# A change to a kernel

A Trainium2 kernel in Tile for eight cores. Each change is traced through the code before it is run; then its result is given, and at the end why.

## The inputs

From the reference program:

~~~python
kernel_name = 'mk_xattn_ffn_d1_seqx_r4_1576ee'
_drawn_inputs = setup_float32
def setup_float32(seed: int=0):
    np.random.seed(seed)
    _w = jnp.asarray
    def _rec_inputs():
        import jax
        import jax.numpy as jnp
        _rk = jax.random.key(0)
        x = 7.22e-05 + 1 * jax.random.normal(jax.random.fold_in(_rk, 1), (32, 128, 512), jnp.float32)
        _lenS = 128 - jax.random.randint(jax.random.fold_in(_rk, 7), (32,), 0, max(1, 128 // 4) + 1, jnp.int32)
        _lenS2 = 128 - jax.random.randint(jax.random.fold_in(_rk, 8), (32,), 0, max(1, 128 // 4) + 1, jnp.int32)
        _ctx_2048P = jax.random.normal(jax.random.fold_in(_rk, 11), (32, 16, 512), jnp.float32)
        _ctx_2048c = jax.random.dirichlet(jax.random.fold_in(_rk, 511), 0.3 * jnp.ones((16,), jnp.float32), (32, 128))
        _ctx_2048t = jnp.einsum('bsk,bkd->bsd', _ctx_2048c, _ctx_2048P)
        _ctx_2048t = _ctx_2048t * jax.lax.rsqrt(jnp.mean(jnp.square(_ctx_2048t)) + 1e-12) * 0.953939
        ctx_2048 = 4.13588e-05 + 0.999923 * (_ctx_2048t + 0.3 * jax.random.normal(jax.random.fold_in(_rk, 611), (32, 128, 512), jnp.float32))
        return (x, ctx_2048)
    x, ctx_2048 = _rec_inputs()
    def _L0_xattn_setup():
        import jax, jax.numpy as jnp
        import numpy as np
        N_HEAD = 8
        key = jax.random.key(0)
        k1, k2, k3 = jax.random.split(key, 3)
        b, d, m = (4, 256, 512)
        c, n = (256, 512)
        q = jax.random.normal(k1, (b, d, m), dtype=jnp.float32)
        k = jax.random.normal(k2, (d // d * b, d, n), dtype=jnp.float32).reshape(b, d, n)
        v = jax.random.normal(k3, (b, c, n), dtype=jnp.float32)
        return {'q': q, 'k': k, 'v': v}
    _L0_xattn_all = _L0_xattn_setup()
    _L0_xattn_in = {k: v for k, v in _L0_xattn_all.items() if k in ()}
    del _L0_xattn_all
    def _L0_ffn_setup():
        import jax, jax.numpy as jnp
        import numpy as np
        DIM = 512
        HIDDEN = 2048
        NUM_EXPERTS = 2
        BATCH, SEQ = (4, 256)
        key = jax.random.key(0)
        k1, k2, k3, k4 = jax.random.split(key, 4)
        x = jax.random.normal(k1, (BATCH, SEQ, DIM), dtype=jnp.float32)
        w_router = jax.random.normal(k2, (NUM_EXPERTS, DIM), dtype=jnp.float32) * (1.0 / np.sqrt(DIM))
        w_fc = jax.random.normal(k3, (NUM_EXPERTS, HIDDEN, DIM), dtype=jnp.float32) * (1.0 / np.sqrt(DIM))
        w_proj = jax.random.normal(k4, (NUM_EXPERTS, DIM, HIDDEN), dtype=jnp.float32) * (1.0 / np.sqrt(HIDDEN))
        return {'x': x, 'w_router': w_router, 'w_fc': w_fc, 'w_proj': w_proj}
    _L0_ffn_all = _L0_ffn_setup()
    _L0_ffn_in = {k: v for k, v in _L0_ffn_all.items() if k in ('w_router', 'w_fc', 'w_proj')}
    del _L0_ffn_all
    return {'x': x, 'ctx_2048': ctx_2048, 'L0_ffn_w_router': _L0_ffn_in['w_router'], 'L0_ffn_w_fc': _L0_ffn_in['w_fc'], 'L0_ffn_w_proj': _L0_ffn_in['w_proj']}
def setup_float32(seed=0):
    import zlib
    import numpy as np
    out = dict(_drawn_inputs(seed))
    spreads = {}
    factors = {}
    for name, (base, spread) in spreads.items():
        noise = np.random.default_rng([zlib.crc32(name.encode()), seed]).standard_normal(out[name].shape)
        drawn = base * np.exp(spread * noise) if base else spread * noise
        out[name] = jnp.asarray(drawn.astype(out[name].dtype))
    for name, factor in factors.items():
        out[name] = (out[name] * factor).astype(out[name].dtype)
    return out
def setup_inputs():
    return {k: jnp.asarray(v).astype(jnp.bfloat16) for k, v in setup_float32(0).items()}
~~~

## The kernel

This version passes the check below.

~~~python
from concourse import mybir
import concourse.bass as bass
BF = mybir.dt.bfloat16
F32 = mybir.dt.float32
I32 = mybir.dt.int32
A = mybir.AluOpType
AF = mybir.ActivationFunctionType
AX = mybir.AxisListType
GROUPS = [list(range(8))]
EPS = 1e-5
NB = 4
def input_shard_spec():
    h8 = ("core_a", "core_b", "hbm")
    return {
        "x": (h8, None, None),
        "ctx_2048": (h8, None, None),
        "L0_ffn_w_fc": (None, h8, None),
        "L0_ffn_w_proj": (None, None, h8),
    }
def kernel(tc, ins, outs):
    nc = tc.nc
    x, ctx = ins["x"], ins["ctx_2048"]
    wr, wfc, wpj = ins["L0_ffn_w_router"], ins["L0_ffn_w_fc"], ins["L0_ffn_w_proj"]
    out = outs[0]
    with (
        tc.sbuf_pool(name="const", bufs=1) as cp,
        tc.sbuf_pool(name="work", bufs=2) as wk,
        tc.sbuf_pool(name="epool", bufs=4) as ep,
        tc.psum_pool(name="ps_s", bufs=1) as ps_s,
        tc.psum_pool(name="ps_uz", bufs=1) as ps_uz,
        tc.psum_pool(name="ps_f", bufs=2) as ps_f,
    ):
        xn = cp.tile([128, NB, 512], BF, name="xn")
        cn = cp.tile([128, NB, 512], BF, name="cn")
        nc.sync.dma_start(out=cn[:, 0, :], in_=ctx[0])
        nc.scalar.dma_start(out=xn[:, 0, :], in_=x[0])
        nc.sync.dma_start(out=cn[:, 1:4, :], in_=ctx[1:4].rearrange("b s d -> s b d"))
        nc.scalar.dma_start(out=xn[:, 1:4, :], in_=x[1:4].rearrange("b s d -> s b d"))
        wfn = cp.tile([128, 2, 2, 512], BF, name="wfn")
        wpn = cp.tile([128, 2, 4, 256], BF, name="wpn")
        for e in range(2):
            nc.sync.dma_start(out=wfn[:, e], in_=wfc[e].rearrange("(a p) d -> p a d", p=128))
        for e in range(2):
            nc.sync.dma_start(out=wpn[:, e], in_=wpj[e].rearrange("(c p) h -> p c h", p=128))
        wrb = cp.tile([128, 2, 512], BF, name="wrb")
        nc.sync.dma_start(out=wrb[:], in_=wr[:, :].unsqueeze(0).broadcast_to([128, 2, 512]))
        ident = cp.tile([128, 128], BF, name="ident")
        nc.gpsimd.memset(ident[:], 1.0)
        nc.gpsimd.affine_select(out=ident[:], in_=ident[:], compare_op=A.is_equal, fill=0.0,
                                base=0, pattern=[[-1, 128]], channel_multiplier=1)
        pidx = cp.tile([128, 1], I32, name="pidx")
        nc.gpsimd.iota(pidx[:], pattern=[[0, 1]], base=0, channel_multiplier=1)
        pbit = cp.tile([128, 1], I32, name="pbit")
        nc.vector.tensor_scalar(pbit[:], pidx[:], 16, None, op0=A.bitwise_and)
        pbf = cp.tile([128, 1], F32, name="pbf")
        nc.vector.tensor_copy(pbf[:], pbit[:])
        mE = cp.tile([128, 1], F32, name="mE")
        mO = cp.tile([128, 1], F32, name="mO")
        nc.vector.tensor_scalar(mE[:], pbf[:], -1.0 / 16, 1.0, op0=A.mult, op1=A.add)
        nc.vector.tensor_scalar(mO[:], pbf[:], 1.0 / 16, None, op0=A.mult)
        mhalf = cp.tile([128, 1], F32, name="mhalf")
        nc.gpsimd.memset(mhalf[:], -0.5)
        vT = cp.tile([128, NB, 4, 8, 17], BF, name="vT")
        nc.gpsimd.memset(vT[:, :, :, :, 16:17], 1.0)
        tri = cp.tile([128, 128], BF, name="tri")
        nc.gpsimd.memset(tri[:], 1.0)
        nc.gpsimd.affine_select(out=tri[:], in_=tri[:], compare_op=A.is_ge, fill=0.0,
                                base=0, pattern=[[1, 128]], channel_multiplier=-1)
        ones = cp.tile([128, 128], BF, name="ones")
        nc.gpsimd.memset(ones[:], 1.0)
        colid = cp.tile([128, 128], F32, name="colid")
        nc.gpsimd.iota(colid[:], pattern=[[1, 128]], base=1, channel_multiplier=0, allow_small_or_imprecise_dtypes=True)
        tp1 = cp.tile([128, 1], F32, name="tp1")
        nc.vector.tensor_copy(tp1[:], pidx[:])
        tm = cp.tile([128, 1], F32, name="tm")
        nc.vector.tensor_scalar(tm[:], tp1[:], -1.0, 128.0, op0=A.mult, op1=A.add)
        nc.vector.tensor_scalar(tp1[:], tp1[:], 1.0, None, op0=A.add)
        zTs = [cp.tile([128, 4, 129], BF, name=f"zT{i}") for i in range(2)]
        for zt in zTs:
            nc.gpsimd.memset(zt[:, :, 0:1], 0.0)
        q = cp.tile([128, NB, 512], BF, name="q")
        kEO = cp.tile([128, NB, 2, 512], BF, name="kEO")
        def stats(src, tag):
            st = wk.tile([128, 6], F32, name="st" + tag)
            mv = wk.tile([128, 2], F32, name="mv" + tag)
            ve = wk.tile([128, 1], F32, name="ve" + tag)
            rs = wk.tile([128, 1], F32, name="rs" + tag)
            nc.vector.bn_stats(out=st[:], in_=src)
            nc.vector.bn_aggr(out=mv[:], in_=st[:])
            nc.vector.tensor_scalar(ve[:], mv[:, 1:2], EPS, None, op0=A.add)
            nc.gpsimd.tensor_tensor(rs[:], ve[:], mhalf[:], op=A.pow)
            return mv, rs
        def prep(b):
            mv, rs = stats(xn[:, b, :], "1")
            nc.vector.tensor_scalar(q[:, b, :], xn[:, b, :], mv[:, 0:1], rs[:, 0:1], op0=A.subtract, op1=A.mult)
            nc.vector.tensor_scalar(kEO[:, b, 0, :], cn[:, b, :], mE[:, 0:1], None, op0=A.mult)
            nc.vector.tensor_scalar(kEO[:, b, 1, :], cn[:, b, :], mO[:, 0:1], None, op0=A.mult)
            vt = ps_f.tile([128, 4, 8, 16], BF, name="vt", tag="f")
            for i in range(4):
                nc.tensor.transpose(vt[:, i].rearrange("p h c -> p (h c)"), cn[:, b, 128 * i:128 * i + 128], ident[:])
            nc.vector.tensor_copy(vT[:, b, :, :, 0:16].rearrange("p i h c -> p (i h) c"), vt[:].rearrange("p i h c -> p (i h) c"))
        wmine = cp.tile([128, 4, 1024], BF, name="wmine")
        wev = [cp.tile([128, 8, 1024], BF, name=f"wev{i}") for i in range(4)]
        def weights():
            k = 0
            for part in range(4):
                e = part % 2
                for half in range(2):
                    pt = ps_f.tile([128, 512], BF, name="wt", tag="f")
                    for s in range(4):
                        t = half * 4 + s
                        if part < 2:
                            dc, a = t // 2, t % 2
                            src = wfn[:, e, a, 128 * dc:128 * dc + 128]
                        else:
                            a, dc = t // 4, t % 4
                            src = wpn[:, e, dc, 128 * a:128 * a + 128]
                        nc.tensor.transpose(pt[:, 128 * s:128 * s + 128], src, ident[:])
                    nc.vector.tensor_copy(wmine[:, part, 512 * half:512 * half + 512], pt[:])
        def fcT(e, hid, dc):
            r, a = hid // 2, hid % 2
            return wev[e][:, r, dc * 256 + a * 128:dc * 256 + a * 128 + 128]
        def pjT(e, hid, dc):
            r, a = hid // 2, hid % 2
            return wev[2 + e][:, r, a * 512 + dc * 128:a * 512 + dc * 128 + 128]
        pvt = {}
        rT = {}
        def qk_exp(banks, which):
            n = len(banks)
            S = ps_s.tile([128, 3 if which == 0 else 2, 512], F32, name=f"S{which}")
            for k, (b, par, i, g) in enumerate(banks):
                nc.tensor.matmul(S[:, k, :], lhsT=kEO[32 * g:32 * g + 32, b, par, 128 * i:128 * i + 128],
                                 rhs=q[32 * g:32 * g + 32, b, :], start=True, stop=True)
            e = ep.tile([128, 3 if which == 0 else 2, 512], BF, name=f"e{which}")
            nc.scalar.activation(e[:, 0:n, :], S[:, 0:n, :], AF.Exp, scale=0.25)
            return e
        def pv(banks, e):
            for k, (b, par, i, g) in enumerate(banks):
                first, last = (i, g) == (0, 0), (i, g) == (3, 3)
                if first:
                    pvt[0] = ps_uz.tile([128, 4, 4, 17], F32, name="pv")
                acc = pvt[0]
                for mt in range(4):
                    nc.tensor.matmul(acc[:, mt, g, :], lhsT=e[:, k, 128 * mt:128 * mt + 128], rhs=vT[:, b, i, 2 * g + par, :],
                                     start=first and mt == 0, stop=last and mt == 3, skip_group_check=True)
                if last:
                    if par == 0:
                        rT[b] = wk.tile([128, 4, 4, 2, 16], BF, name="rT")
                    rz = wk.tile([128, 16], F32, name="rz")
                    nc.vector.reciprocal(rz[:].rearrange("p (m g) -> p m g", m=4), acc[:, :, :, 16])
                    nc.vector.tensor_tensor(rT[b][:, :, :, par, :].rearrange("p m g c -> p (m g) c"), acc[:, :, :, 0:16].rearrange("p m g c -> p (m g) c"),
                                            rz[:].unsqueeze(2).broadcast_to([128, 16, 16]), op=A.mult)
        wdc = cp.tile([128, 512], F32, name="wdc")
        def router_setup():
            nc.vector.tensor_tensor(wdc[:], wrb[:, 1, :], wrb[:, 0, :], op=A.subtract)
            sm = wk.tile([128, 1], F32, name="sm")
            nc.vector.reduce_sum(sm[:], wdc[:], axis=AX.X)
            nc.vector.tensor_scalar(sm[:], sm[:], 1.0 / 512, None, op0=A.mult)
            nc.vector.tensor_scalar(wdc[:], wdc[:], sm[:, 0:1], None, op0=A.subtract)
        def ffn(b):
            rp = ps_f.tile([128, 4, 128], BF, name="rp", tag="f")
            for mt in range(4):
                nc.tensor.transpose(rp[:, mt, :], rT[b][:, mt].rearrange("p g r c -> p (g r c)"), ident[:])
            x1 = wk.tile([128, 512], F32, name="x1")
            nc.vector.tensor_tensor(x1[:], rp[:].rearrange("p a b -> p (a b)"), xn[:, b, :], op=A.add)
            yield
            mv, rs = stats(x1[:], "2")
            z = wk.tile([128, 512], BF, name="z")
            nc.vector.tensor_scalar(z[:], x1[:], mv[:, 0:1], rs[:, 0:1], op0=A.subtract, op1=A.mult)
            junk = wk.tile([128, 512], F32, name="junk")
            d0 = wk.tile([128, 1], F32, name="d0")
            nc.vector.scalar_tensor_tensor(junk[:], x1[:], rs[:, 0:1], wdc[:], op0=A.mult, op1=A.mult, accum_out=d0[:])
            e1 = wk.tile([128, 1], F32, name="e1")
            nc.vector.tensor_scalar(e1[:], d0[:], 0.0, None, op0=A.is_gt)
            e1b = wk.tile([128, 1], BF, name="e1b")
            nc.vector.tensor_copy(e1b[:], e1[:])
            base = wk.tile([128, 1], F32, name="base")
            nc.vector.scalar_tensor_tensor(base[:], e1[:], tm[:, 0:1], tp1[:], op0=A.mult, op1=A.add)
            cs = ps_f.tile([128, 2], F32, name="cs", tag="f")
            nc.tensor.matmul(cs[:, 0:1], lhsT=tri[:], rhs=e1b[:], start=True, stop=True)
            nc.tensor.matmul(cs[:, 1:2], lhsT=ones[:], rhs=e1b[:], start=True, stop=True)
            nI = wk.tile([1, 2], I32, name="nI")
            nc.vector.tensor_scalar(nI[:, 0:1], cs[0:1, 1:2], -1.0, 129.0, op0=A.mult, op1=A.add)
            nc.vector.tensor_scalar(nI[:, 1:2], cs[0:1, 1:2], 1.0, None, op0=A.max)
            slot = wk.tile([128, 1], F32, name="slot")
            nc.vector.tensor_tensor(slot[:], base[:], cs[:, 0:1], op=A.subtract)
            P = wk.tile([128, 128], BF, name="P")
            nc.vector.tensor_scalar(P[:], colid[:], slot[:, 0:1], None, op0=A.is_equal)
            r0, r1 = nc.tensor.shape_register(4 + 2 * (b % 2)), nc.tensor.shape_register(5 + 2 * (b % 2))
            N0 = nc.tensor.value_load(nI[0:1, 0:1], min_val=1, max_val=129)
            N1 = nc.tensor.value_load(nI[0:1, 1:2], min_val=1, max_val=128)
            nc.tensor.move_shape([r0, r1], [[(1, N0)], [(-1, N1)]])
            zp = ps_f.tile([128, 4, 128], F32, name="zp", tag="f")
            for dc in range(4):
                nc.tensor.matmul(zp[:, dc, :], lhsT=z[:, 128 * dc:128 * dc + 128], rhs=P[:], start=True, stop=True)
            zT = zTs[b % 2]
            nc.vector.tensor_copy(zT[:, :, 1:129], zp[:])
            yield
            pp = ps_f.tile([128, 128], BF, name="pp", tag="f")
            nc.tensor.transpose(pp[:], P[:], ident[:])
            PT = wk.tile([128, 128], BF, name="PT")
            nc.vector.tensor_copy(PT[:], pp[:])
            nab = wk.tile([128, 1], F32, name="nab")
            nc.vector.tensor_scalar(nab[:], d0[:], -1.0, None, op0=A.mult)
            nc.vector.tensor_tensor(nab[:], nab[:], d0[:], op=A.min)
            pe = wk.tile([128, 1], F32, name="pe")
            nc.scalar.activation(pe[:], nab[:], AF.Exp)
            nc.vector.tensor_scalar(pe[:], pe[:], 1.0, None, op0=A.add)
            pw = wk.tile([128, 1], F32, name="pw")
            nc.vector.reciprocal(pw[:], pe[:])
            def dyn(ap):
                return [(1, ap[:, ::-1].shape_from_register(r1)), (0, ap.shape_from_register(r0))]
            aT = wk.tile([128, 16, 129], BF, name="aT")
            for h0 in range(0, 16, 3):
                nh = min(3, 16 - h0)
                h = ps_f.tile([128, 3, 129], F32, name="h", tag="f")
                for hh in range(nh):
                    for e, o in dyn(h[:, hh, :]):
                        for dc in range(4):
                            nc.tensor.matmul(o, lhsT=fcT(e, h0 + hh, dc), rhs=dyn(zT[:, dc, :])[1 - e][1], start=(dc == 0), stop=(dc == 3))
                hf = h[:, 0:nh, :].rearrange("p a b -> p (a b)")
                rl = wk.tile([128, 387], BF, name="rl")
                nc.scalar.activation(rl[:, 0:nh * 129], hf, AF.Relu, scale=0.5)
                lk = wk.tile([128, 387], BF, name="lk")
                nc.vector.scalar_tensor_tensor(lk[:, 0:nh * 129], hf, 0.5, rl[:, 0:nh * 129], op0=A.mult, op1=A.add)
                nc.vector.tensor_tensor(aT[:, h0:h0 + nh, :].rearrange("p a b -> p (a b)"), lk[:, 0:nh * 129], lk[:, 0:nh * 129], op=A.mult)
                yield
            yT = wk.tile([128, 4, 129], BF, name="yT")
            for dp in range(2):
                y = ps_f.tile([128, 2, 129], F32, name="y", tag="f")
                for dd in range(2):
                    for e, o in dyn(y[:, dd, :]):
                        for hid in range(16):
                            nc.tensor.matmul(o, lhsT=pjT(e, hid, 2 * dp + dd), rhs=dyn(aT[:, hid, :])[1 - e][1], start=(hid == 0), stop=(hid == 15))
                    yield
                nc.vector.tensor_copy(yT[:, 2 * dp:2 * dp + 2, :], y[:])
            ys = ps_f.tile([128, 4, 128], BF, name="ys", tag="f")
            for dc in range(4):
                nc.tensor.transpose(ys[:, dc, :], yT[:, dc, 1:129], ident[:])
            yb = wk.tile([128, 512], BF, name="yb")
            nc.vector.tensor_copy(yb[:], ys[:].rearrange("p a b -> p (a b)"))
            o = ps_f.tile([128, 512], F32, name="o", tag="f")
            nc.tensor.matmul(o[:], lhsT=PT[:], rhs=yb[:], start=True, stop=True)
            x2 = wk.tile([128, 512], BF, name="x2")
            nc.vector.scalar_tensor_tensor(x2[:], o[:], pw[:, 0:1], x1[:], op0=A.mult, op1=A.add)
            yield
            gath = wk.tile([128, 8, 512], BF, name="gath")
            with tc.collective(replica_groups=GROUPS, shared_outs=[gath[:]], sems=1) as cc:
                cc.remote_dma_broadcast_einops(gath[:], x2[:], remote_sem=cc.sems[0], repeat="R p f -> S p R f")
                cc.wait_inc(cc.sems[0], 16, acquire=[gath[:]])
            nc.sync.dma_start(out=out.rearrange("(r b) s d -> b s r d", b=NB)[b], in_=gath[:])
        prep(0)
        router_setup()
        gens = []
        def pump(n):
            for _ in range(n):
                if gens:
                    try:
                        next(gens[0])
                    except StopIteration:
                        gens.pop(0)
        seq = [(b, par, i, g) for b in range(NB) for par in range(2) for i in range(4) for g in range(4)]
        tiles = []
        p = 0
        while p < len(seq):
            n = min(3 if len(tiles) % 2 == 0 else 2, len(seq) - p)
            tiles.append(seq[p:p + n])
            p += n
        pend = []
        prepped = 0
        for t, banks in enumerate(tiles):
            e = qk_exp(banks, t % 2)
            pend.append((banks, e))
            if t == 0:
                weights()
                with tc.collective(replica_groups=GROUPS, shared_outs=[w[:] for w in wev], sems=4) as cc:
                    for w in range(4):
                        cc.remote_dma_broadcast_einops(wev[w][:], wmine[:, w, :], remote_sem=cc.sems[w], repeat="R p f -> S p R f")
                    for w in range(4):
                        cc.wait_inc(cc.sems[w], 16, acquire=[wev[w][:]])
            b, par, i, g = banks[-1]
            if prepped == b and (par, i) >= (1, 0) and b + 1 < NB:
                prep(b + 1)
                prepped = b + 1
            if len(pend) > 2:
                bk, ee = pend.pop(0)
                pv(bk, ee)
                if bk[-1][1:] == (1, 3, 3) or any(k[1:] == (1, 3, 3) for k in bk):
                    gens.append(ffn(bk[0][0]))
            pump(1)
        while pend:
            bk, ee = pend.pop(0)
            pv(bk, ee)
            if any(k[1:] == (1, 3, 3) for k in bk):
                gens.append(ffn(bk[0][0]))
            pump(1)
        while gens:
            pump(1)
~~~

## The check

Each version is built for the chip and then run in the instruction-level simulator with its race detector on. The run must end, and the outputs must be finite and agree with the reference within bounds. A version can fail by a data race, a semaphore race, a deadlock, NaN or inf, wrong values, a read of memory that it has not written, or a refusal by the build. The simulator fills memory that was never written with NaN and refuses most reads of bytes that still belong to an earlier tile. Tile gives a tile its slot at its first write; tiles of one tag take their slots in the order in which the code first writes them, while other ready work may be reordered; a deadlock over slots is found when the kernel is built.

## Change 1, to the kernel above

~~~diff
--- before.py
+++ after.py
@@ -9,6 +9,7 @@
 GROUPS = [list(range(8))]
 EPS = 1e-5
 NB = 4
+ET = mybir.EngineType
 def input_shard_spec():
     h8 = ("core_a", "core_b", "hbm")
     return {
@@ -32,17 +33,19 @@
     ):
         xn = cp.tile([128, NB, 512], BF, name="xn")
         cn = cp.tile([128, NB, 512], BF, name="cn")
-        nc.sync.dma_start(out=cn[:, 0, :], in_=ctx[0])
-        nc.scalar.dma_start(out=xn[:, 0, :], in_=x[0])
-        nc.sync.dma_start(out=cn[:, 1:4, :], in_=ctx[1:4].rearrange("b s d -> s b d"))
-        nc.scalar.dma_start(out=xn[:, 1:4, :], in_=x[1:4].rearrange("b s d -> s b d"))
+        nc.sync.dma_start(out=xn[:, 0, :], in_=x[0])
+        nc.scalar.dma_start(out=cn[:, 0, :], in_=ctx[0])
+        warm = cp.tile([128, 1], F32, name="warm")
+        nc.vector.memset(warm[:], 0.0)
+        wrb = cp.tile([128, 2, 512], BF, name="wrb")
         wfn = cp.tile([128, 2, 2, 512], BF, name="wfn")
         wpn = cp.tile([128, 2, 4, 256], BF, name="wpn")
         for e in range(2):
             nc.sync.dma_start(out=wfn[:, e], in_=wfc[e].rearrange("(a p) d -> p a d", p=128))
         for e in range(2):
             nc.sync.dma_start(out=wpn[:, e], in_=wpj[e].rearrange("(c p) h -> p c h", p=128))
-        wrb = cp.tile([128, 2, 512], BF, name="wrb")
+        nc.sync.dma_start(out=xn[:, 1:4, :], in_=x[1:4].rearrange("b s d -> s b d"))
+        nc.sync.dma_start(out=cn[:, 1:4, :], in_=ctx[1:4].rearrange("b s d -> s b d"))
         nc.sync.dma_start(out=wrb[:], in_=wr[:, :].unsqueeze(0).broadcast_to([128, 2, 512]))
         ident = cp.tile([128, 128], BF, name="ident")
         nc.gpsimd.memset(ident[:], 1.0)
@@ -78,6 +81,13 @@
         zTs = [cp.tile([128, 4, 129], BF, name=f"zT{i}") for i in range(2)]
         for zt in zTs:
             nc.gpsimd.memset(zt[:, :, 0:1], 0.0)
+        nc.scalar.activation(warm[:], warm[:], AF.Exp)
+        held = [0]
+        def falloc(shape, dt, name):
+            held[0] += 1
+            return ps_f.tile(shape, dt, name=name, tag="f")
+        def ffree():
+            held[0] -= 1
         q = cp.tile([128, NB, 512], BF, name="q")
         kEO = cp.tile([128, NB, 2, 512], BF, name="kEO")
         def stats(src, tag):
@@ -92,21 +102,25 @@
             return mv, rs
         def prep(b):
             mv, rs = stats(xn[:, b, :], "1")
-            nc.vector.tensor_scalar(q[:, b, :], xn[:, b, :], mv[:, 0:1], rs[:, 0:1], op0=A.subtract, op1=A.mult)
             nc.vector.tensor_scalar(kEO[:, b, 0, :], cn[:, b, :], mE[:, 0:1], None, op0=A.mult)
             nc.vector.tensor_scalar(kEO[:, b, 1, :], cn[:, b, :], mO[:, 0:1], None, op0=A.mult)
-            vt = ps_f.tile([128, 4, 8, 16], BF, name="vt", tag="f")
+            yield 0, 700, 1
+            nc.vector.tensor_scalar(q[:, b, :], xn[:, b, :], mv[:, 0:1], rs[:, 0:1], op0=A.subtract, op1=A.mult)
+            vt = falloc([128, 4, 8, 16], BF, "vt")
             for i in range(4):
                 nc.tensor.transpose(vt[:, i].rearrange("p h c -> p (h c)"), cn[:, b, 128 * i:128 * i + 128], ident[:])
+            yield 300, 300
             nc.vector.tensor_copy(vT[:, b, :, :, 0:16].rearrange("p i h c -> p (i h) c"), vt[:].rearrange("p i h c -> p (i h) c"))
+            ffree()
+            yield 0, 0
         wmine = cp.tile([128, 4, 1024], BF, name="wmine")
         wev = [cp.tile([128, 8, 1024], BF, name=f"wev{i}") for i in range(4)]
         def weights():
-            k = 0
             for part in range(4):
                 e = part % 2
                 for half in range(2):
-                    pt = ps_f.tile([128, 512], BF, name="wt", tag="f")
+                    yield 0, 0, 1
+                    pt = falloc([128, 512], BF, "wt")
                     for s in range(4):
                         t = half * 4 + s
                         if part < 2:
@@ -116,7 +130,22 @@
                             a, dc = t // 4, t % 4
                             src = wpn[:, e, dc, 128 * a:128 * a + 128]
                         nc.tensor.transpose(pt[:, 128 * s:128 * s + 128], src, ident[:])
+                    yield 300, 300
                     nc.vector.tensor_copy(wmine[:, part, 512 * half:512 * half + 512], pt[:])
+                    ffree()
+            with tc.collective(replica_groups=GROUPS, shared_outs=[w[:] for w in wev], sems=4) as cc:
+                for w in range(4):
+                    cc.remote_dma_broadcast_einops(wev[w][:], wmine[:, w, :], remote_sem=cc.sems[w], repeat="R p f -> S p R f")
+                for w in range(4):
+                    cc.wait_inc(cc.sems[w], 16, acquire=[wev[w][:]])
+            yield 0, 2000
+            nc.vector.tensor_tensor(wdc[:], wrb[:, 1, :], wrb[:, 0, :], op=A.subtract)
+            sm = wk.tile([128, 1], F32, name="sm")
+            nc.vector.reduce_sum(sm[:], wdc[:], axis=AX.X)
+            nc.vector.tensor_scalar(sm[:], sm[:], 1.0 / 512, None, op0=A.mult)
+            nc.vector.tensor_scalar(wdc[:], wdc[:], sm[:, 0:1], None, op0=A.subtract)
+            yield 0, 0
+        wdc = cp.tile([128, 512], F32, name="wdc")
         def fcT(e, hid, dc):
             r, a = hid // 2, hid % 2
             return wev[e][:, r, dc * 256 + a * 128:dc * 256 + a * 128 + 128]
@@ -150,115 +179,118 @@
                     nc.vector.reciprocal(rz[:].rearrange("p (m g) -> p m g", m=4), acc[:, :, :, 16])
                     nc.vector.tensor_tensor(rT[b][:, :, :, par, :].rearrange("p m g c -> p (m g) c"), acc[:, :, :, 0:16].rearrange("p m g c -> p (m g) c"),
                                             rz[:].unsqueeze(2).broadcast_to([128, 16, 16]), op=A.mult)
-        wdc = cp.tile([128, 512], F32, name="wdc")
-        def router_setup():
-            nc.vector.tensor_tensor(wdc[:], wrb[:, 1, :], wrb[:, 0, :], op=A.subtract)
-            sm = wk.tile([128, 1], F32, name="sm")
-            nc.vector.reduce_sum(sm[:], wdc[:], axis=AX.X)
-            nc.vector.tensor_scalar(sm[:], sm[:], 1.0 / 512, None, op0=A.mult)
-            nc.vector.tensor_scalar(wdc[:], wdc[:], sm[:, 0:1], None, op0=A.subtract)
         def ffn(b):
-            rp = ps_f.tile([128, 4, 128], BF, name="rp", tag="f")
+            yield 0, 700, 1
+            rp = falloc([128, 4, 128], BF, "rp")
             for mt in range(4):
                 nc.tensor.transpose(rp[:, mt, :], rT[b][:, mt].rearrange("p g r c -> p (g r c)"), ident[:])
+            yield 300, 200
             x1 = wk.tile([128, 512], F32, name="x1")
             nc.vector.tensor_tensor(x1[:], rp[:].rearrange("p a b -> p (a b)"), xn[:, b, :], op=A.add)
-            yield
+            ffree()
+            junk = wk.tile([128, 512], BF, name="junk")
+            d0 = wk.tile([128, 1], F32, name="d0")
+            nc.vector.scalar_tensor_tensor(junk[:], x1[:], 1.0, wdc[:], op0=A.mult, op1=A.mult, accum_out=d0[:])
+            e1 = wk.tile([128, 1], BF, name="e1")
+            nc.vector.tensor_scalar(e1[:], d0[:], 0.0, None, op0=A.is_gt)
             mv, rs = stats(x1[:], "2")
-            z = wk.tile([128, 512], BF, name="z")
-            nc.vector.tensor_scalar(z[:], x1[:], mv[:, 0:1], rs[:, 0:1], op0=A.subtract, op1=A.mult)
-            junk = wk.tile([128, 512], F32, name="junk")
-            d0 = wk.tile([128, 1], F32, name="d0")
-            nc.vector.scalar_tensor_tensor(junk[:], x1[:], rs[:, 0:1], wdc[:], op0=A.mult, op1=A.mult, accum_out=d0[:])
-            e1 = wk.tile([128, 1], F32, name="e1")
-            nc.vector.tensor_scalar(e1[:], d0[:], 0.0, None, op0=A.is_gt)
-            e1b = wk.tile([128, 1], BF, name="e1b")
-            nc.vector.tensor_copy(e1b[:], e1[:])
             base = wk.tile([128, 1], F32, name="base")
             nc.vector.scalar_tensor_tensor(base[:], e1[:], tm[:, 0:1], tp1[:], op0=A.mult, op1=A.add)
-            cs = ps_f.tile([128, 2], F32, name="cs", tag="f")
-            nc.tensor.matmul(cs[:, 0:1], lhsT=tri[:], rhs=e1b[:], start=True, stop=True)
-            nc.tensor.matmul(cs[:, 1:2], lhsT=ones[:], rhs=e1b[:], start=True, stop=True)
+            yield 0, 1400, 1
+            cs = falloc([128, 2], F32, "cs")
+            nc.tensor.matmul(cs[:, 0:1], lhsT=tri[:], rhs=e1[:], start=True, stop=True)
+            nc.tensor.matmul(cs[:, 1:2], lhsT=ones[:], rhs=e1[:], start=True, stop=True)
             nI = wk.tile([1, 2], I32, name="nI")
-            nc.vector.tensor_scalar(nI[:, 0:1], cs[0:1, 1:2], -1.0, 129.0, op0=A.mult, op1=A.add)
-            nc.vector.tensor_scalar(nI[:, 1:2], cs[0:1, 1:2], 1.0, None, op0=A.max)
             slot = wk.tile([128, 1], F32, name="slot")
             nc.vector.tensor_tensor(slot[:], base[:], cs[:, 0:1], op=A.subtract)
             P = wk.tile([128, 128], BF, name="P")
             nc.vector.tensor_scalar(P[:], colid[:], slot[:, 0:1], None, op0=A.is_equal)
+            nc.vector.tensor_scalar(nI[:, 0:1], cs[0:1, 1:2], -1.0, 129.0, op0=A.mult, op1=A.add)
+            nc.vector.tensor_scalar(nI[:, 1:2], cs[0:1, 1:2], 1.0, None, op0=A.max)
+            ffree()
+            z = wk.tile([128, 512], BF, name="z")
+            nc.vector.tensor_scalar(z[:], x1[:], mv[:, 0:1], rs[:, 0:1], op0=A.subtract, op1=A.mult)
+            yield 70, 1200, 1
+            zp = falloc([128, 4, 128], F32, "zp")
+            for dc in range(4):
+                nc.tensor.matmul(zp[:, dc, :], lhsT=z[:, 128 * dc:128 * dc + 128], rhs=P[:], start=True, stop=True)
+            zT = zTs[b % 2]
+            nc.vector.tensor_copy(zT[:, :, 1:129], zp[:])
+            ffree()
             r0, r1 = nc.tensor.shape_register(4 + 2 * (b % 2)), nc.tensor.shape_register(5 + 2 * (b % 2))
             N0 = nc.tensor.value_load(nI[0:1, 0:1], min_val=1, max_val=129)
             N1 = nc.tensor.value_load(nI[0:1, 1:2], min_val=1, max_val=128)
             nc.tensor.move_shape([r0, r1], [[(1, N0)], [(-1, N1)]])
-            zp = ps_f.tile([128, 4, 128], F32, name="zp", tag="f")
-            for dc in range(4):
-                nc.tensor.matmul(zp[:, dc, :], lhsT=z[:, 128 * dc:128 * dc + 128], rhs=P[:], start=True, stop=True)
-            zT = zTs[b % 2]
-            nc.vector.tensor_copy(zT[:, :, 1:129], zp[:])
-            yield
-            pp = ps_f.tile([128, 128], BF, name="pp", tag="f")
-            nc.tensor.transpose(pp[:], P[:], ident[:])
-            PT = wk.tile([128, 128], BF, name="PT")
-            nc.vector.tensor_copy(PT[:], pp[:])
             nab = wk.tile([128, 1], F32, name="nab")
-            nc.vector.tensor_scalar(nab[:], d0[:], -1.0, None, op0=A.mult)
-            nc.vector.tensor_tensor(nab[:], nab[:], d0[:], op=A.min)
+            nc.vector.tensor_tensor(nab[:], d0[:], rs[:], op=A.mult)
+            ndb = wk.tile([128, 1], F32, name="ndb")
+            nc.vector.tensor_scalar(ndb[:], nab[:], -1.0, None, op0=A.mult)
+            nc.vector.tensor_tensor(nab[:], nab[:], ndb[:], op=A.min)
             pe = wk.tile([128, 1], F32, name="pe")
             nc.scalar.activation(pe[:], nab[:], AF.Exp)
-            nc.vector.tensor_scalar(pe[:], pe[:], 1.0, None, op0=A.add)
-            pw = wk.tile([128, 1], F32, name="pw")
-            nc.vector.reciprocal(pw[:], pe[:])
+            yield 300, 900
             def dyn(ap):
                 return [(1, ap[:, ::-1].shape_from_register(r1)), (0, ap.shape_from_register(r0))]
             aT = wk.tile([128, 16, 129], BF, name="aT")
             for h0 in range(0, 16, 3):
                 nh = min(3, 16 - h0)
-                h = ps_f.tile([128, 3, 129], F32, name="h", tag="f")
+                yield 0, 0, 1
+                h = falloc([128, 3, 129], F32, "h")
                 for hh in range(nh):
                     for e, o in dyn(h[:, hh, :]):
                         for dc in range(4):
                             nc.tensor.matmul(o, lhsT=fcT(e, h0 + hh, dc), rhs=dyn(zT[:, dc, :])[1 - e][1], start=(dc == 0), stop=(dc == 3))
+                    yield 270, 0
                 hf = h[:, 0:nh, :].rearrange("p a b -> p (a b)")
                 rl = wk.tile([128, 387], BF, name="rl")
                 nc.scalar.activation(rl[:, 0:nh * 129], hf, AF.Relu, scale=0.5)
                 lk = wk.tile([128, 387], BF, name="lk")
                 nc.vector.scalar_tensor_tensor(lk[:, 0:nh * 129], hf, 0.5, rl[:, 0:nh * 129], op0=A.mult, op1=A.add)
+                ffree()
                 nc.vector.tensor_tensor(aT[:, h0:h0 + nh, :].rearrange("p a b -> p (a b)"), lk[:, 0:nh * 129], lk[:, 0:nh * 129], op=A.mult)
-                yield
+            yield 0, 0, 1
+            pp = falloc([128, 128], BF, "pp")
+            nc.tensor.transpose(pp[:], P[:], ident[:])
+            yield 70, 1200
+            PT = wk.tile([128, 128], BF, name="PT")
+            nc.vector.tensor_copy(PT[:], pp[:])
+            ffree()
+            nc.vector.tensor_scalar(pe[:], pe[:], 1.0, None, op0=A.add)
+            pw = wk.tile([128, 1], F32, name="pw")
+            nc.vector.reciprocal(pw[:], pe[:])
             yT = wk.tile([128, 4, 129], BF, name="yT")
             for dp in range(2):
-                y = ps_f.tile([128, 2, 129], F32, name="y", tag="f")
+                yield 0, 0, 1
+                y = falloc([128, 2, 129], F32, "y")
                 for dd in range(2):
                     for e, o in dyn(y[:, dd, :]):
                         for hid in range(16):
                             nc.tensor.matmul(o, lhsT=pjT(e, hid, 2 * dp + dd), rhs=dyn(aT[:, hid, :])[1 - e][1], start=(hid == 0), stop=(hid == 15))
-                    yield
+                            if hid % 8 == 7:
+                                yield 270, 0
                 nc.vector.tensor_copy(yT[:, 2 * dp:2 * dp + 2, :], y[:])
-            ys = ps_f.tile([128, 4, 128], BF, name="ys", tag="f")
+                ffree()
+            yield 0, 500, 1
+            ys = falloc([128, 4, 128], BF, "ys")
             for dc in range(4):
                 nc.tensor.transpose(ys[:, dc, :], yT[:, dc, 1:129], ident[:])
+            yield 300, 200
             yb = wk.tile([128, 512], BF, name="yb")
             nc.vector.tensor_copy(yb[:], ys[:].rearrange("p a b -> p (a b)"))
-            o = ps_f.tile([128, 512], F32, name="o", tag="f")
+            ffree()
+            yield 0, 500, 1
+            o = falloc([128, 512], F32, "o")
             nc.tensor.matmul(o[:], lhsT=PT[:], rhs=yb[:], start=True, stop=True)
+            yield 270, 200
             x2 = wk.tile([128, 512], BF, name="x2")
             nc.vector.scalar_tensor_tensor(x2[:], o[:], pw[:, 0:1], x1[:], op0=A.mult, op1=A.add)
-            yield
+            ffree()
             gath = wk.tile([128, 8, 512], BF, name="gath")
             with tc.collective(replica_groups=GROUPS, shared_outs=[gath[:]], sems=1) as cc:
                 cc.remote_dma_broadcast_einops(gath[:], x2[:], remote_sem=cc.sems[0], repeat="R p f -> S p R f")
                 cc.wait_inc(cc.sems[0], 16, acquire=[gath[:]])
             nc.sync.dma_start(out=out.rearrange("(r b) s d -> b s r d", b=NB)[b], in_=gath[:])
-        prep(0)
-        router_setup()
-        gens = []
-        def pump(n):
-            for _ in range(n):
-                if gens:
-                    try:
-                        next(gens[0])
-                    except StopIteration:
-                        gens.pop(0)
+            yield 0, 0
         seq = [(b, par, i, g) for b in range(NB) for par in range(2) for i in range(4) for g in range(4)]
         tiles = []
         p = 0
@@ -266,33 +298,59 @@
             n = min(3 if len(tiles) % 2 == 0 else 2, len(seq) - p)
             tiles.append(seq[p:p + n])
             p += n
-        pend = []
-        prepped = 0
-        for t, banks in enumerate(tiles):
-            e = qk_exp(banks, t % 2)
-            pend.append((banks, e))
-            if t == 0:
-                weights()
-                with tc.collective(replica_groups=GROUPS, shared_outs=[w[:] for w in wev], sems=4) as cc:
-                    for w in range(4):
-                        cc.remote_dma_broadcast_einops(wev[w][:], wmine[:, w, :], remote_sem=cc.sems[w], repeat="R p f -> S p R f")
-                    for w in range(4):
-                        cc.wait_inc(cc.sems[w], 16, acquire=[wev[w][:]])
-            b, par, i, g = banks[-1]
-            if prepped == b and (par, i) >= (1, 0) and b + 1 < NB:
-                prep(b + 1)
-                prepped = b + 1
-            if len(pend) > 2:
-                bk, ee = pend.pop(0)
-                pv(bk, ee)
-                if bk[-1][1:] == (1, 3, 3) or any(k[1:] == (1, 3, 3) for k in bk):
-                    gens.append(ffn(bk[0][0]))
-            pump(1)
-        while pend:
-            bk, ee = pend.pop(0)
-            pv(bk, ee)
-            if any(k[1:] == (1, 3, 3) for k in bk):
-                gens.append(ffn(bk[0][0]))
-            pump(1)
-        while gens:
-            pump(1)
+        gens = []
+        now = [0]
+        def start(g, prio):
+            gens.append([prio, 0, now[0], g])
+            return gens[-1]
+        def pump_one(limit=None):
+            ok = [g for g in gens if g[2] <= now[0] and (limit is None or g is limit) and (held[0] < 2 or not g[1])]
+            if not ok:
+                return False
+            g = min(ok, key=lambda r: (r[0], r[2]))
+            try:
+                g[1] = 0
+                cost, lat, *slot = next(g[3])
+                g[1] = len(slot)
+                now[0] += cost
+                g[2] = now[0] + lat
+            except StopIteration:
+                gens.remove(g)
+            return True
+        def finish(g):
+            while g in gens:
+                if not pump_one(g) and not pump_one():
+                    now[0] = min(r[2] for r in gens if r[2] > now[0])
+        def fill(until):
+            while now[0] < until and pump_one():
+                pass
+            now[0] = max(now[0], until)
+        with tc.manual_schedule(engines={ET.PE, ET.Activation, ET.DVE}):
+            finish(start(prep(0), 0))
+            start(weights(), 5)
+            es = {0: qk_exp(tiles[0], 0)}
+            prepped = 0
+            preps = {}
+            for t, banks in enumerate(tiles):
+                s0 = now[0]
+                b, par, i, g = tiles[min(t + 2, len(tiles) - 1)][-1]
+                if b + 1 < NB and b + 1 not in preps and (par, i) >= (0, 2):
+                    preps[b + 1] = start(prep(b + 1), 1)
+                if t + 1 < len(tiles):
+                    nb = tiles[t + 1][-1][0]
+                    if nb in preps:
+                        finish(preps[nb])
+                    es[t + 1] = qk_exp(tiles[t + 1], (t + 1) % 2)
+                    now[0] += 400
+                if t > 0:
+                    pv(tiles[t - 1], es.pop(t - 1))
+                    now[0] += 130 * len(tiles[t - 1])
+                    done = [k[0] for k in tiles[t - 1] if k[1:] == (1, 3, 3)]
+                    if done:
+                        start(ffn(done[0]), 2 + done[0])
+                fill(s0 + (1350 if len(banks) == 3 else 920))
+            pv(tiles[-1], es.pop(len(tiles) - 1))
+            start(ffn(NB - 1), 0)
+            while gens:
+                if not pump_one():
+                    now[0] = min(g[2] for g in gens if g[2] > now[0])
~~~

### Trace

1. The diff, in order.
   - `ET` is a new alias. The loads of `xn`, `cn`, `wrb` are reordered and moved between the sync and scalar queues.
   - `warm` [128,1] is new: a DVE memset, then an `AF.Exp` on it.
   - `falloc`/`ffree` count live tiles of tag "f" (`ps_f`, bufs=2) in `held`.
   - `prep`, `weights` and `ffn` become generators yielding `(cost, lat[, slot])`. The weights collective and the `wdc` setup move into `weights`.
   - `ffn`: `d0` drops `rs`, `e1` becomes BF, `junk` becomes BF, `pe` takes `d0*rs`, and `pp`/`PT` move after the `h` loop.
   - The driver becomes `start`, `pump_one`, `finish`, `fill`, inside `tc.manual_schedule(engines={ET.PE, ET.Activation, ET.DVE})`.

2. Loads and `warm`. Every slice of `xn`, `cn`, `wfn`, `wpn`, `wrb` still has a DMA before its first reader. `warm` is written by `nc.vector.memset` before the activation reads it. Both operands are SBUF fp32, legal for their engines. Closed.

3. Router arithmetic. `rs` is positive, so `d0 > 0` has the same sign without it. `nab = d0*rs`, `ndb = -nab`, then the min gives −|d|, as before. `e1` holds 0 or 1, exact in bf16, and serves as matmul rhs and as DVE input. Closed.

4. Is `wdc` written before `ffn(0)` reads it? `weights` has priority 5 and eight halves of cost 300, latency 300. At t=0 the clock stands at 400 after `qk_exp`; one half brings 700, the next is not ready until 1000, so `fill` stops and jumps to 1350. At t=1 (790 used of 920) one more half is traced. So about one half per tile: the last near t=7, the collective near t=8, then latency 2000 and `wdc` near t=10. Bank 31 ends batch 0 in tile 12, so `start(ffn(0))` comes at t=13. Closed by the schedule's arithmetic.

5. Does tag "f" overflow its two slots? Each `falloc` follows a yield with a third element, and `pump_one` requires `held[0] < 2 or not g[1]`. Yields between `falloc` and `ffree` have two elements, so a holder can always proceed. `h` may outlive a neighbour's tile, but slots come from a free pool. Closed for this tag.

6. The `wk` tiles, bufs=2, have no such counter. `x1` is the long-lived one: written in the segment after `rp`, last read by `nc.vector.scalar_tensor_tensor(x2[:], o[:], pw[:, 0:1], x1[:], ...)` in the final segment. Two batches may be open; can a third write `x1` before the oldest has traced its `x2`? The old driver ran only `gens[0]`, so one `ffn` was open at a time. The new one takes any ready generator.

7. Budget. An even tile uses 400 + 260 = 660 of 1350; `fill` then fits three steps of 270 (930, 1200, 1470). An odd tile uses 400 + 390 = 790 of 920 and fits one. So four steps per two tiles. One `ffn` has 16 steps of 270 in `h` and 2·2·2·2 = 16 in `y`: 32 steps, about 16 tiles, plus its latencies.

8. `ffn(0)` by hand. Start t=13; `rp` t=14; `x1` t=16, after `prep(2)` took a turn; `cs` t=17; `zp` t=19; first `h` step t=21. The 16 `h` steps end near t=29, with `prep(3)` taking one turn. `pp` is traced at t=30, and `y` runs from t=31 to t=38. `ffn(1)`, started at t=26 (bank 63 is in tile 25), is below it in priority and gets its first yield at t=30.

9. `ffn(2)` starts at t=39 (bank 95 is in tile 38), with the clock reset to 0 at the start of t=39. At 790 `ffn(0)` copies `y` and yields 500; `ffn(1)` traces `rp`, reaching 1090. At t=40 (clock 1750) `ffn(0)` traces `ys` to 2050, `ffn(1)` writes its `x1` and yields 1400, `ffn(2)` yields 700. At t=41 (3230) `ffn(0)` copies `yb` and yields 500; `ffn(1)` is not ready until 3450; `ffn(2)` traces `rp`, to 3530. At t=42 (4190) `ffn(0)` traces `o`, to 4460, ready at 4660; `ffn(1)` traces `cs`, to 4530; now `ffn(2)`, ready since 3730, traces its `x1`, while the `x2` of `ffn(0)` is still untraced.

10. That instant depends on exact clock sums, so a coarser check is due. At t=39 `ffn(1)` still has all 32 steps of 270 ahead, 8640. The tiles t=39 to 50 offer about 12 × 540, roughly 6500. There are 51 tiles (26 of three, 25 of two), so `ffn(1)` cannot be done when the loop ends. Then `start(ffn(NB - 1), 0)` gives `ffn(3)` priority 0, above `ffn(1)` at 3 and `ffn(2)` at 4. It traces `rp` after 700 and writes `x1` about 500 later, a handful of steps on, with `ffn(1)` mid-way and `ffn(2)` also open. Three `x1` tiles for two slots, whatever the rounding in step 9.

11. Consequence. The third `x1` add waits for the oldest `x1` to be released, and that release needs the `x2` operation, which stands later in the traced order. Both are `nc.vector` operations, and DVE is among the engines of `manual_schedule`, which by its name keeps the written order; the Trainium skill states the VectorE queue is strict FIFO in its PSUM page. The add therefore waits on an operation behind it on its own engine: a cycle over slots.

12. Other places. `rT[3]` takes the slot of `rT[1]` at t=45, after the `rp` of `ffn(1)` at t=39, so it closes. `zTs[b % 2]` and the shape registers `4 + 2 * (b % 2)` are also shared by batches 1 and 3. With `ffn(3)` traced over an open `ffn(1)`, its `move_shape` would replace values that later-traced `y` matmuls of `ffn(1)` still use. That would be a fault in the run, such as wrong values, if the build went through. `finish` takes the min over a non-empty list, since a slot holder is always ready or timed.

13. Ranking. The slot cycle on `x1` follows from program order alone, on every run, and is met at build, first at the batch 2 `x1` or at the latest at batch 3. The fault of step 12 would need the build to finish. The forecast is a deadlock over the `wk` slots.

Verdict before the run: it deadlocks (chance of passing: 5 in 100).

### Result

The version deadlocked.

~~~text
concourse.bass_interp.DeadlockException: Deadlock detected!
Tile x1_1405 (needed by I-1406, InstTensorTensor from kernel.py::189) is waiting for a slot of tag 'x1' (without tag= or offset=, a tile's tag is its name) of pool 'work' (bufs=2); all of that tag's slots are held by x1_1348, x1_561.
Tile cs_1422 (needed by I-1423, InstMatmult from kernel.py::201) is waiting for a slot of tag 'f' of pool 'ps_f' (bufs=2); all of that tag's slots are held by o_1403, rp_1385.
If the tiles on a line above must be live at the same time, raise bufs= for their tag or give some of them another tag.
Core 0, ins I-1409, InstTensorScalarPtr from kernel.py::193 deadlocked waiting for instruction I-1406, InstTensorTensor from kernel.py::189 to complete in instruction I-1409
Core 0, ins I-1411, InstTensorScalarPtr from kernel.py::195 deadlocked waiting for instruction I-1409, InstTensorScalarPtr from kernel.py::193 to complete in instruction I-1411
Core 0, ins I-1416, InstBNStats from kernel.py::98 deadlocked waiting for instruction I-1406, InstTensorTensor from kernel.py::189 to complete in instruction I-1416
Core 0, ins I-1416, InstBNStats from kernel.py::98 deadlocked waiting for instruction I-1411, InstTensorScalarPtr from kernel.py::195 to start in instruction I-1416
Core 0, ins I-1417, InstBNStatsAggregate from kernel.py::99 deadlocked waiting for instruction I-1416, InstBNStats from kernel.py::98 to complete in instruction I-1417
Core 0, ins I-1418, InstTensorScalarPtr from kernel.py::100 deadlocked waiting for instruction I-1417, InstBNStatsAggregate from kernel.py::99 to complete in instruction I-1418
Core 0, ins I-1419, InstTensorTensor from kernel.py::101 deadlocked waiting for instruction I-1418, InstTensorScalarPtr from kernel.py::100 to complete in instruction I-1419
Core 0, ins I-1421, InstTensorScalarPtr from kernel.py::198 deadlocked waiting for instruction I-1411, InstTensorScalarPtr from kernel.py::195 to complete in instruction I-1421
[cut]
~~~

## Trying a fix

Steps 9 and 11 found it: x1_1405 is batch 2's `x1`; holders x1_561 and x1_1348 are batches 0 and 1. cs_1422 lacks a slot as o_1403 and rp_1385 wait behind that add. `ffn(b)` must wait for `ffn(b - 2)`, covering step 10's batch 3 and step 12's registers.

~~~diff
--- before.py
+++ after.py
@@ -180,5 +180,8 @@
                     nc.vector.tensor_tensor(rT[b][:, :, :, par, :].rearrange("p m g c -> p (m g) c"), acc[:, :, :, 0:16].rearrange("p m g c -> p (m g) c"),
                                             rz[:].unsqueeze(2).broadcast_to([128, 16, 16]), op=A.mult)
+        ffn_done = set()
         def ffn(b):
+            while b > 1 and b - 2 not in ffn_done:
+                yield 0, 200
             yield 0, 700, 1
             rp = falloc([128, 4, 128], BF, "rp")
@@ -291,4 +294,5 @@
                 cc.wait_inc(cc.sems[0], 16, acquire=[gath[:]])
             nc.sync.dma_start(out=out.rearrange("(r b) s d -> b s r d", b=NB)[b], in_=gath[:])
+            ffn_done.add(b)
             yield 0, 0
         seq = [(b, par, i, g) for b in range(NB) for par in range(2) for i in range(4) for g in range(4)]
~~~

Batches 0 and 2, and 1 and 3, can no longer overlap in traced order, so each two-slot tag, `zTs` entry and register pair has its last use traced before reuse. A waiting generator holds no tag "f" slot and polls with a positive latency, so the driver ends. `rT[3]` still follows the `rp` of `ffn(1)`. The remaining risk is a separate fault in the interleaved collectives or dynamic shapes that the build had hidden. Chance of passing: 82 in 100.

The patched version passed the check.

The run confirms that the gate removes the slot cycle; it was not run on a chip. It cures the fault. It gives up overlap between `ffn(b)` and `ffn(b - 2)`, the early `rp` included, while neighbouring batches still interleave. "wait behind that add" fits o_1403; rp_1385's reader is the add itself. `zTs` and the registers were not tested alone.

## Why change 1 failed

A slot returns only after its tile's last reader, and with DVE order kept that reader must not stand behind the write that waits for the slot. The rule comes from the code and from the message's advice on `bufs=`; its "to start" line shows the traced order being kept. Before the change, `next(gens[0])` finished one `ffn` before another began.

On a chip. The build stops while the instructions are being ordered, so no program exists and nothing reaches a chip.

The trace in hindsight. The forecast was right. Steps 9 and 11 decided it: a third `x1` before the `x2` of `ffn(0)`, both on DVE.

Step 9 is false at "`ffn(1)` traces `cs`, to 4530": with `rp` of `ffn(2)` and `o` of `ffn(0)` live, `held[0]` is 2 and the slot flag of `ffn(1)` bars it. The add is traced at 4460, and that `cs` comes after it, as the order of the ids in the message bears out.

Step 11's "by its name keeps the written order" was a guess; the message supports it. The result settles the doubt that step 10 raises about step 9: batch 2 closes the cycle, not first batch 3. Step 1 is false for `wrb`, without effect on the forecast: its tile line moves, and its load stays on the sync queue, after the other loads.

Step 4's clock values for t=0 leave out the 1300 that `finish(start(prep(0), 0))` has already spent. They hold only when counted from the start of the tile, and its tile numbers stand.

Step 12's second fault, the shape registers reused by batch 3, was not run. The patched version blocks it with the same gate, `while b > 1 and b - 2 not in ffn_done:`.

To carry over. When a driver that ran one generator at a time becomes one that interleaves them with engine order fixed, count for each rotating tag how many generators can hold a live tile before the oldest one's last reader is traced, including tags that the driver's own counter does not cover.
